# A change to a kernel

A Trainium2 kernel in raw Bass. Each change is traced through the code before it is run; then its result is given, and at the end why.

## The inputs

From the reference program:

~~~python
kernel_name = 'mk_vit_tower_d1_tok_img1024_r4_b16b6e'
~~~

The reference program's inputs, by name, type and shape:

~~~text
x: float32 [32, 3, 224, 224]
L0_tok_W: float32 [256, 588]
L0_tok_b: float32 [256]
L0_attn_wq: float32 [256, 256]
L0_attn_wk: float32 [256, 64]
L0_attn_wv: float32 [256, 64]
L0_attn_wo: float32 [256, 256]
L0_ffn_clip_x: float32 [1]
L0_ffn_clip_down: float32 [1]
L0_ffn_w_gate: float32 [704, 256]
L0_ffn_w_up: float32 [704, 256]
L0_ffn_w_down: float32 [256, 704]
~~~

## The kernel

This version passes the check below. Parts that the changes do not touch are left out, as marked.

~~~python
from contextlib import ExitStack
import numpy as np
import concourse.bass as bass
from concourse import mybir
F32 = mybir.dt.float32
BF16 = mybir.dt.bfloat16
FP16 = mybir.dt.float16
ALU = mybir.AluOpType
ACT = mybir.ActivationFunctionType
AX = mybir.AxisListType
P = 128
IMAGES, CHANNELS, PATCH, GRID = 32, 3, 14, 16
TOKENS = GRID * GRID
TB = TOKENS // P
D = 256
DC = D // P
K_PATCH = CHANNELS * PATCH * PATCH
KC = -(-(K_PATCH + 1) // P)
K_LAST = K_PATCH + 1 - (KC - 1) * P
HEADS, KV, HD = 16, 4, 16
GROUPS = HEADS // KV
QK = HEADS + KV
QKV_COLS = (HEADS + 2 * KV) * HD
I = 704
IM = -(-I // P)
IH = I - (IM - 1) * P
EPS = 1e-5
QMAX = 127.0
ROUND = 1.5 * 2.0 ** 23
MASKED = -1e30
M_UNIT = 64.0
SCALE = HD ** -0.5
UNITS = 12
JOBS_OF_UNITS = [(0, 0), (1, 0), (1, 1)]
# ... lines 35 to 40 stand in the diff
        self.pair, self.offset = pair, offset
        self.known = isinstance(pair, int)
        self.n = 2 * pair + offset
        self.parity = offset % 2
        self.half = pair + offset // 2
# ... lines 46 to 60 left out
def wait(eng, sem, value):
    if isinstance(value, int) and value <= 0:
        return
    eng.wait_ge(sem, value)
JOBS = [("patch", 0), ("patch", 1), ("max_t", 0), ("max_t", 1), ("o_t", 0), ("o_t", 1), ("stack_t", 0), ("on_t", 0),
        ("x_t", 0), ("qkv", 0), ("qkv", 1), ("out", 0)]
ROLE = {"patch": 2, "x_t": 2, "qkv": 2, "max_t": 1, "stack_t": 1, "o_t": -1, "on_t": -1, "out": -1}
PER_IMAGE = {"patch": 2, "x_t": 1, "qkv": 2, "max_t": 2, "stack_t": 3, "o_t": 2, "on_t": 1, "out": 1}
def vit_layer(nc, x_t, w_emb, w_qkv, w_o, w_gate, w_up, w_down, clips, rope, eye, tri, out):
    with ExitStack() as ctx:
        def sem(name):
            return ctx.enter_context(nc.semaphore(name))
# ... lines 73 to 98 stand in the diff
        wo = part(DC * D).rearrange("p (c e) -> p c e", c=DC)
        xn = part(TB * D).rearrange("p (b e) -> p b e", b=TB)
        xn_t = part(DC * TOKENS).rearrange("p (c t) -> p c t", c=DC)
# ... lines 102 to 115 left out
        on = part(TB * D).rearrange("p (b e) -> p b e", b=TB)
        on_t = part(DC * TOKENS).rearrange("p (c t) -> p c t", c=DC)
        xn2 = part(TB * D).rearrange("p (b e) -> p b e", b=TB)
        eye_f = part(P)
        eye_h = part(P, FP16)
        tri_f = part(P)
        tri_b = part(P, BF16)
# ... lines 123 to 133 left out
        sums = part(TB * HEADS).rearrange("p (b h a) -> p b h a", b=TB, a=1)
        gate_n = ffn[:, 0:IM * D].rearrange("p (m e) -> p m e", m=IM)
        up_n = ffn[:, IM * D:2 * IM * D].rearrange("p (m e) -> p m e", m=IM)
        gate_q = ffn[:, 2 * IM * D:5 * IM * D // 2].bitcast(BF16).rearrange("p (m e) -> p m e", m=IM)
        up_q = ffn[:, 5 * IM * D // 2:3 * IM * D].bitcast(BF16).rearrange("p (m e) -> p m e", m=IM)
        down_n = part(DC * I).rearrange("p (c i) -> p c i", c=DC)
        down_q = part(DC * I, BF16).rearrange("p (c i) -> p c i", c=DC)
# ... lines 141 to 159 stand in the diff
        weights_quantised = sem("weights_quantised")
        weights_turned = sem("weights_turned")
        weights_ready = sem("weights_ready")
        xt_loaded = [sem("xt_loaded0"), sem("xt_loaded1")]
        done = {k: sem(f"{k}_done") for k in ROLE}
        read = {k: sem(f"{k}_read") for k in ROLE}
# ... lines 166 to 182 left out
        exp_done = sem("exp_done")
        masked = sem("masked")
        pv_done = sem("pv_done")
        o_copied = sem("o_copied")
        sums_ready = sem("sums_ready")
        h1_stored = sem("h1_stored")
# ... lines 189 to 192 left out
        peak_ready = sem("peak_ready")
        scales = sem("scales")
        peak_spread = sem("peak_spread")
# ... lines 196 to 205 stand in the diff
        up_done = sem("up_done")
# ... lines 207 to 223 stand in the diff
            eng.sem_inc(waits_passed, 1)
        def h_of(img, tb=None):
            if tb is None:
                return h_all[:, bass.ds(img.n * (TB * D), TB * D)]
            return h_all[:, bass.ds(img.n * (TB * D) + tb * D, D)]
        block = ctx.enter_context(nc.Block())
        @block.sync
# ... lines 231 to 258 stand in the diff
            with sp.Fori(2, IMAGES // 2) as i:
                for k in range(2):
                    sp.wait_ge(done["patch"], 4 * i + (2 * k - 2))
                    load_x(k, 2 * i + k)
                    store_h1(2 * i + (k - 4))
# ... lines 264 to 290 stand in the diff
                at = JOBS.index(job)
                back = 2
                while True:
                    turn, place = divmod(at - back, len(JOBS))
                    kind, nth = JOBS[place]
                    img = x + (ROLE[kind] + turn)
                    if img.exists():
                        wait(pe, read[kind], img.n * PER_IMAGE[kind] + (nth + 1))
                        break
                    back += 2
                    if turn < -3:
                        break
                return shared[at % 2]
# ... lines 304 to 309 stand in the diff
                    k = P if c < KC - 1 else K_LAST
                    mm = pe.matmul(b[:, 0:D], xt[z.parity][0:k, c, tb * P:(tb + 1) * P], we[0:k, c, :],
                                   start=(c == 0), stop=(c == KC - 1))
                mm.then_inc(done["patch"], 1)
            def x_turn(x):
# ... lines 315 to 320 stand in the diff
                                          xn[:, tb, c * P:(c + 1) * P], eye_f)
                mm.then_inc(done["x_t"], 1)
            def project(x, tb):
                z = x + 2
                b = take_bank(x, ("qkv", tb))
                pe.wait_ge(read["x_t"], z.n + 1)
                for c in range(DC):
                    mm = pe.matmul(b[:, 0:QKV_COLS], xn_t[:, c, tb * P:(tb + 1) * P], wqkv[:, c, :],
                                   start=(c == 0), stop=(c == DC - 1))
                mm.then_inc(done["qkv"], 1)
            def max_turn(x, tb):
# ... lines 332 to 336 left out
                for g in range(5):
                    mm = pe.transpose(b[:, g * 64:(g + 1) * 64].bitcast(FP16),
                                      max_stack[:, tb, 4 * g:4 * g + 4, :].rearrange("p h k -> p (h k)"), eye_h)
                mm.then_inc(done["max_t"], 1)
            def stack_turn(x, part_):
# ... lines 342 to 356 left out
                mm.then_inc(done["stack_t"], 1)
# ... lines 358 to 390 left out
            def attend(x, g):
# ... lines 392 to 394 left out
                if g % 2 == 0:
                    wait(pe, o_copied, x.n * 2 + (g // 2 - 1))
# ... lines 397 to 399 left out
                for kv in range(KV):
                    pe.matmul(b[32 * kv:32 * kv + 32, cols:cols + TOKENS], v[:, 0, kv, :],
                              probs[:, 4 * (g % 2) + kv, 0:2, :], start=True, stop=False,
                              skip_group_check=True)
                for kv in range(KV):
                    mm = pe.matmul(b[32 * kv:32 * kv + 32, cols + P:cols + TOKENS], v[:, 1, kv, :],
                                   probs[:, 4 * (g % 2) + kv, 2, :], start=False, stop=True,
                                   skip_group_check=True)
                mm.then_inc(pv_done, 1)
            def o_turn(x, tb):
                w = x + -1
                b = take_bank(x, ("o_t", tb))
                if tb == 0:
                    pe.wait_ge(o_copied, w.n * 2 + 2)
                for g in range(GROUPS):
                    mm = pe.transpose(b[:, g * P:(g + 1) * P], o_sb[:, g, tb * P:(tb + 1) * P], eye_f)
                mm.then_inc(done["o_t"], 1)
            def on_turn(x):
                w = x + -1
                b = take_bank(x, ("on_t", 0))
                pe.wait_ge(read["o_t"], w.n * 2 + 2)
                for c in range(DC):
                    for tb in range(TB):
                        mm = pe.transpose(b[:, (c * TB + tb) * P:(c * TB + tb + 1) * P],
                                          on[:, tb, c * P:(c + 1) * P], eye_f)
                mm.then_inc(done["on_t"], 1)
            def out_project(x):
                w = x + -1
                b = take_bank(x, ("out", 0))
                pe.wait_ge(read["on_t"], w.n + 1)
                for tb in range(TB):
                    for c in range(DC):
# ... lines 432 to 459 stand in the diff
                if z:
                    patch(x, 0)
                if w:
                    attend(x + -1, 3)
                for h in range(HEADS):
                    if X:
# ... lines 466 to 495 left out
                    if h == 14 and X:
                        attend(x, 2)
                if y:
# ... lines 499 to 507 stand in the diff
                    for t in range(GTT):
                        o = (c * GTT + t) * 64
# ... lines 510 to 515 stand in the diff
                    slot = m % 3
                    for b, w, freed, signal in ((bank[2 + slot], wg_t, silu_ready, gate_done),
                                                (bank[5 + slot], wu_t, act_ready, up_done)):
                        wait(pe, freed, g * IM + (m - 2))
                        if m < IM - 1:
                            for c in range(DC):
                                mm = pe.matmul(b[:, :], w[:, c, m * P:(m + 1) * P], xs[:, c, :],
                                               start=(c == 0), stop=(c == DC - 1))
                        else:
                            for half in range(2):
                                for c in range(DC):
                                    mm = pe.matmul(b[IH * half:IH * (half + 1), 0:GT // 2], w[:, c, m * P:I],
# ... lines 528 to 554 stand in the diff
            with pe.Fori(1, NG // 2) as i:
                down(2 * i, 0)
                down(2 * i + 1, 1)
        @block.scalar
        def _(act):
            def embedded(x, tb):
# ... lines 561 to 563 left out
                act.activation(h_of(z, tb), shared[JOBS.index(("patch", tb)) % 2][:, 0:D],
                               ACT.Copy).then_inc(read["patch"], 1)
            def x_turned(x):
                z = x + 2
                act.wait_ge(done["x_t"], z.n + 1)
                wait(act, done["qkv"], z.n * 2)
                act.activation(xn_t.rearrange("p c t -> p (c t)"), shared[JOBS.index(("x_t", 0)) % 2][:, :],
                               ACT.Copy).then_inc(read["x_t"], 1)
            def projected(x, tb):
                z = x + 2
                act.wait_ge(done["qkv"], z.n * 2 + (tb + 1))
                if tb == 0:
                    wait(act, rot_a_ready, z.n)
                    wait(act, rot_b_ready, z.n)
                    wait(act, v_ready, z.n)
                act.activation(qkv[:, tb, :], shared[JOBS.index(("qkv", tb)) % 2][:, 0:QKV_COLS], ACT.Copy).then_inc(read["qkv"], 1)
            def values(x):
                y = x + 1
                act.wait_ge(read["qkv"], y.n * 2 + 2)
                wait(act, pv_done, y.n * 4 - 4)
                act.activation(v_aug[y.parity][:, :, :, 0:HD],
                               qkv[:, :, QK * HD:QKV_COLS].rearrange("p b (h d) -> p b h d", h=KV),
                               ACT.Copy).then_inc(v_ready, 1)
            def high(x):
                z = x + 2
                act.wait_ge(qk_ready, z.n + 1)
                wait(act, done["max_t"], z.n * 2)
                wait(act, stack_copied, z.n * 2)
# ... lines 592 to 637 left out
            act.wait_ge(consts_loaded, CONSTS)
            act.activation(small[:, 2:4], small[:, 0:2], ACT.Exp, scale=-1.0).then_inc(sig_ready, 1)
            act.wait_ge(consts_ready, 1)
            def step(x):
# ... lines 642 to 670 left out
                    if h == 15 and z:
                        high(x)
                if y:
# ... lines 674 to 728 stand in the diff
                pool.wait_ge(exp_done, x.n * HEADS + (2 * r + 2))
                fence(pool)
                p = diagonals[:, 4 * (r % 4):4 * (r % 4) + 4, :]
                pool.affine_select(out=p, in_=p, pattern=[[0, 4], [1, P]], compare_op=ALU.is_ge,
                                   fill=0.0, base=0, channel_multiplier=-1).then_inc(masked, 1)
            def rotate(x):
                z = x + 2
                pool.wait_ge(read["qkv"], z.n * 2 + 2)
                wait(pool, qk_ready, z.n)
                for tb in range(TB):
                    op = pool.tensor_tensor(
                        rot_a[:, tb, :, :], qkv[:, tb, 0:QK * HD].rearrange("p (h d) -> p h d", h=QK),
                        rope_s[:, 0, tb:tb + 1, :].to_broadcast([P, QK, HD]), ALU.mult)
                op.then_inc(rot_a_ready, 1)
            def power(ready, n, to, of, signal):
# ... lines 744 to 750 stand in the diff
                for r in range(8):
                    if X:
                        mask(x, r)
# ... lines 754 to 761 left out
            pool.partition_all_reduce(small[:, 5:6], small[:, 4:5], P, bass.bass_isa.ReduceOp.max).then_inc(
                peak_spread, 1)
            pool.wait_ge(act_peak, 1)
            pool.partition_all_reduce(small[:, 9:10], small[:, 8:9], P, bass.bass_isa.ReduceOp.max).then_inc(
                peak_spread, 1)
        @block.vector
        def _(dve):
            steps = [0]
            def link(op):
# ... lines 771 to 816 stand in the diff
                wait(dve, qk_ready, z.n)
                for tb in range(TB):
                    src = qkv[:, tb, 0:QK * HD].rearrange("p (h d) -> p h d", h=QK)
                    for half in range(2):
                        to = slice(8 * half, 8 * half + 8)
                        of = slice(8 - 8 * half, 16 - 8 * half)
                        op = dve.tensor_tensor(rot_b[:, tb, :, to], src[:, :, of],
                                               rope_s[:, 1, tb:tb + 1, to].to_broadcast([P, QK, 8]), ALU.mult)
                op.then_inc(rot_b_ready, 1)
            def add_rotated(x):
                z = x + 2
                dve.wait_ge(rot_b_ready, z.n + 1)
                wait(dve, high_ready, z.n * 2)
                wait(dve, low_ready, z.n)
                wait(dve, stack_copied, z.n * 2)
                dve.wait_ge(rot_a_ready, z.n + 1)
                dve.tensor_tensor(flat(qk), flat(rot_a), flat(rot_b), ALU.add).then_inc(qk_ready, 1)
            def flat(t):
                return t.rearrange("p b h d -> p (b h d)")
            def low(x):
                z = x + 2
                dve.wait_ge(high_ready, z.n * 2 + 1)
                dve.tensor_tensor(max_stack[:, :, 0:HEADS, 16:32], qk[:, :, 0:HEADS, :],
                                  max_stack[:, :, 0:HEADS, 0:16], ALU.subtract).then_inc(low_ready, 1)
            def fill_stack(x):
# ... lines 842 to 844 left out
                wait(dve, done["stack_t"], y.n * 3)
                dve.tensor_copy(stack[:, :, :, 0:32], max_stack).then_inc(stack_copied, 1)
                dve.tensor_tensor(stack[:, :, HEADS:QK, 32:48], qk[:, :, HEADS:QK, :],
                                  max_stack[:, :, HEADS:QK, 0:16], ALU.subtract).then_inc(stack_copied, 1)
            def max_turned(x):
                y = x + 1
                dve.wait_ge(done["max_t"], y.n * 2 + 1)
                wait(dve, unit_scored, y.n * UNITS)
# ... lines 853 to 920 left out
            def peak_of(w):
                dve.wait_ge(rstd2_ready, w.n + 1)
                for tb in range(TB):
                    dve.tensor_scalar(xn2[:, tb, :], h_of(w, tb), mv2[:, tb, 0:1], rstd2s[:, tb:tb + 1],
                                      ALU.subtract, ALU.mult).then_inc(xn2_ready, 1)
# ... lines 926 to 929 left out
                dve.tensor_reduce(peak[:, bass.ds(w.n, 1)], xn2, AX.XY, ALU.max,
                                  apply_absolute_value=True).then_inc(peak_ready, 1)
            def step(x):
# ... lines 933 to 954 left out
                if w:
                    norm2_stats(x)
                if z:
# ... lines 958 to 963 stand in the diff
            dve.wait_ge(peak_spread, 1)
            link(dve.tensor_scalar(small[:, 6:7], small[:, 5:6], small[:, 10:11], None, ALU.mult))
            link(dve.reciprocal(small[:, 7:8], small[:, 6:7]))
            dve.tensor_scalar(gate_scale[:, :], w_scale[:, 0:2 * IM], small[:, 6:7], None, ALU.mult)
# ... lines 968 to 998 stand in the diff
            pass_b(NG - 2, 0)
            pass_b(NG - 1, 1, ahead=False)
            link(dve.engine_nop())
            link(dve.tensor_reduce(small[:, 8:9], peak[:, 0:NG], AX.X, ALU.max))
            dve.engine_nop().then_inc(act_peak, 1)
            dve.wait_ge(peak_spread, 2)
# ... lines 1005 to 1037 stand in the diff
    a = {k: np.asarray(v) for k, v in inputs.items()}
    x, w, b = a["x"], a["L0_tok_W"], a["L0_tok_b"]
    px = x.reshape(IMAGES, CHANNELS, GRID, PATCH, GRID, PATCH).transpose(0, 1, 3, 5, 2, 4)
    px = px.reshape(IMAGES, K_PATCH, TOKENS)
    pad = KC * P - K_PATCH - 1
    px = np.concatenate([px, np.ones((IMAGES, 1, TOKENS), x.dtype), np.zeros((IMAGES, pad, TOKENS), x.dtype)], 1)
    px = px.reshape(IMAGES, KC, P, TOKENS).transpose(0, 2, 1, 3)
    we = np.concatenate([w.T, b[None, :], np.zeros((pad, D), w.dtype)], 0).reshape(KC, P, D).transpose(1, 0, 2)
    def by_rows(m):
        return m.reshape(DC, P, -1).transpose(1, 0, 2)
    wqkv = by_rows(np.concatenate([a["L0_attn_wq"], a["L0_attn_wk"], a["L0_attn_wv"]], 1))
    clips = np.concatenate([a["L0_ffn_clip_x"], a["L0_ffn_clip_down"]])[None, :].repeat(P, 0)
    half = HD // 2
# ... lines 1051 to 1070 left out
~~~

## The check

Each version is built for the chip and then run in the instruction-level simulator with its race detector on. The run must end, and the outputs must be finite and agree with the reference within bounds. A version can fail by a data race, a semaphore race, a deadlock, NaN or inf, wrong values, a read of memory that it has not written, or a refusal by the build. The simulator fills memory that was never written with NaN and refuses most reads of bytes that still belong to an earlier tile.

## Change 1, to the kernel above

~~~diff
--- before.py
+++ after.py
@@ -35,6 +35,9 @@
 GT = 512
 NG = IMAGES * TOKENS // GT
 GTT = GT // P
+BY_SCALAR = (1, 4)
+BY_VECTOR = tuple(m for m in range(IM) if m not in BY_SCALAR)
+QUANTISE_AFTER = {-2: (0,), 31: (1,), 32: (2,)}
 A_COLS = (IM - 1) * GT + GT // 2
 class Image:
     def __init__(self, pair, offset):
@@ -73,26 +76,28 @@
         def sb(name, shape, dt):
             return ctx.enter_context(nc.sbuf_tensor(name, shape, dt))
         act_all = sb("act_all", [P, NG * A_COLS], F32)
-        wg_t = sb("wg_t", [P, DC, I], BF16)
-        wu_t = sb("wu_t", [P, DC, I], BF16)
+        wg_t = sb("wg_t", [P, DC, I], BF16)[:, :, :]
+        wu_t = sb("wu_t", [P, DC, I], BF16)[:, :, :]
         wd_t = sb("wd_t", [P, IM, D], BF16)
         w_scale = sb("w_scale", [P, 2 * IM + DC], F32)
         down_row = sb("down_row", [P, D], F32)
         mean2 = sb("mean2", [P, IMAGES * TB], F32)
         rstd2 = sb("rstd2", [P, IMAGES * TB], F32)
         peak = sb("peak", [P, 32], F32)
-        small = sb("small", [P, 16], F32)
+        small = sb("small", [P, 18], F32)
+        low_bias, round_bias = small[:, 16:17], small[:, 17:18]
         gate_scale = sb("gate_scale", [P, 2 * IM], F32)
         eye_b = sb("eye_b", [P, P], BF16)
         ffn = sb("ffn", [P, 5120], F32)
+        H_AT = NG * A_COLS - IMAGES * TB * D
+        h_all = act_all[:, H_AT:NG * A_COLS]
         at = [0]
         def part(cols, dt=F32, rows=P):
             words = cols if dt == F32 else cols // 2
             view = act_all[0:rows, at[0]:at[0] + words]
             at[0] += words
-            assert at[0] <= NG * A_COLS
+            assert at[0] <= H_AT
             return view if dt == F32 else view.bitcast(dt)
-        h_all = part(IMAGES * TB * D)
         xt = [part(KC * TOKENS).rearrange("p (c t) -> p c t", c=KC) for _ in range(2)]
         we = part(KC * D).rearrange("p (c e) -> p c e", c=KC)
         wqkv = part(DC * QKV_COLS).rearrange("p (c e) -> p c e", c=DC)
@@ -141,19 +146,24 @@
         w_inv = part(2 * IM + DC)
         down_diag = part(DC * P).rearrange("p (c h) -> p c h", c=DC)
         ones = part(P)
-        h_in = [ffn[:, 1024 * k:1024 * (k + 1)].rearrange("p (t e) -> p t e", t=GTT) for k in range(3)]
+        x_buf = [ffn[:, 1024 * k:1024 * (k + 1)].rearrange("p (t e) -> p t e", t=GTT) for k in range(2)]
         xq = ffn[:, 2048:2560].bitcast(BF16).rearrange("p (t e) -> p t e", t=GTT)
         xq_t = [ffn[:, 2560 + 512 * k:3072 + 512 * k].bitcast(BF16).rearrange("p (c t) -> p c t", c=DC)
                 for k in range(2)]
         silu = [ffn[:, 3584 + 512 * k:4096 + 512 * k] for k in range(2)]
-        aq = ffn[:, 3072:3072 + A_COLS // 2].bitcast(BF16)
-        scaled = ffn[:, 4608:5120]
+        h_in = [ffn[:, 1024 * k:1024 * (k + 1)].rearrange("p (t e) -> p t e", t=GTT) for k in range(4)]
+        scaled = ffn[:, 4096:4608]
+        wg_free, wu_free = (w.rearrange("p c i -> p (c i)") for w in (wg_t, wu_t))
+        aq = [wg_free[:, 0:GT], wg_free[:, GT:2 * GT], wu_free[:, 0:GT], wu_free[:, GT:2 * GT],
+              ffn[:, 4608:4608 + GT // 2].bitcast(BF16), wg_free[:, 2 * GT:2 * GT + GT // 2]]
         bank = [ctx.enter_context(nc.psum_tensor(f"bank{k}", [P, 512], F32)) for k in range(8)]
         shared = bank[0:2]
         st_bank = bank[2:4]
         max_bank = bank[4:6]
         o_bank = bank[6:8]
+        emb_loaded = sem("emb_loaded")
         consts_loaded = sem("consts_loaded")
+        ffn_loaded = sem("ffn_loaded")
         waits_passed = sem("waits_passed")
         consts_ready = sem("consts_ready")
         prep = sem("prep")
@@ -196,10 +206,9 @@
         sig_ready = sem("sig_ready")
         x_scale_ready = sem("x_scale_ready")
         h_scale_ready = sem("h_scale_ready")
-        h_loaded = [sem(f"h_loaded{k}") for k in range(3)]
         x_scaled = sem("x_scaled")
-        x_clipped = sem("x_clipped")
         x_rounded = sem("x_rounded")
+        xq_ready = sem("xq_ready")
         xq_turned = sem("xq_turned")
         xq_t_ready = sem("xq_t_ready")
         gate_done = sem("gate_done")
@@ -207,17 +216,17 @@
         silu_ready = sem("silu_ready")
         act_ready = sem("act_ready")
         act_peak = sem("act_peak")
-        g_loaded = [sem(f"g_loaded{k}") for k in range(3)]
+        g_loaded = [sem(f"g_loaded{k}") for k in range(4)]
+        a_rounded = [sem("a_rounded_scalar"), sem("a_rounded_vector")]
         a_clipped = sem("a_clipped")
-        a_shifted = sem("a_shifted")
         aq_ready = sem("aq_ready")
         down_done = sem("down_done")
         down_scaled = sem("down_scaled")
         down_read = sem("down_read")
         y_ready = sem("y_ready")
-        y_stored = sem("y_stored")
-        N_CONSTS = 14
-        CONSTS = 16 * N_CONSTS
+        down_scale_ready = sem("down_scale_ready")
+        y_stored = [sem(f"y_stored{k}") for k in range(4)]
+        CONSTS, FFN_WEIGHTS = 16 * 6, 16 * 7
         out_rows = out.rearrange("b (t p) e -> p b t e", p=P)
         out_grp = out.rearrange("(g a) (t p) e -> p g (a t) e", p=P, a=2)
         def fence(eng):
@@ -231,28 +240,28 @@
         def _(sp):
             def load_x(par, n):
                 sp.dma_start(xt[par], x_t[n]).then_inc(xt_loaded[par], 16)
-            sp.dma_start(we, w_emb).then_inc(consts_loaded, 16)
+            sp.dma_start(we, w_emb).then_inc(emb_loaded, 16)
             load_x(0, 0)
             sp.dma_start(eye_f, eye).then_inc(consts_loaded, 16)
             sp.dma_start(tri_f, tri).then_inc(consts_loaded, 16)
+            sp.dma_start(small[:, 0:2], clips).then_inc(consts_loaded, 16)
+            sp.dma_start(wqkv, w_qkv).then_inc(consts_loaded, 16)
             sp.dma_start(rope_s, rope).then_inc(consts_loaded, 16)
-            sp.dma_start(wqkv, w_qkv).then_inc(consts_loaded, 16)
+            load_x(1, 1)
             sp.dma_start(wo, w_o).then_inc(consts_loaded, 16)
-            sp.dma_start(small[:, 0:2], clips).then_inc(consts_loaded, 16)
-            load_x(1, 1)
             for natural, w in ((gate_n, w_gate), (up_n, w_up)):
                 full = (IM - 1) * P
                 sp.dma_start(natural[:, 0:IM - 1, :],
-                             w[0:full, :].rearrange("(m p) e -> p m e", p=P)).then_inc(consts_loaded, 16)
+                             w[0:full, :].rearrange("(m p) e -> p m e", p=P)).then_inc(ffn_loaded, 16)
                 for half in range(2):
                     sp.dma_start(natural[IH * half:IH * (half + 1), IM - 1, :],
-                                 w[full:I, :]).then_inc(consts_loaded, 16)
+                                 w[full:I, :]).then_inc(ffn_loaded, 16)
             def store_h1(n):
                 sp.wait_ge(read["out"], n + 1)
                 sp.dma_start(out_rows[:, bass.ds(n, 1)] if not isinstance(n, int) else out_rows[:, n:n + 1],
                              h_all[:, bass.ds(n * (TB * D), TB * D)].rearrange("p (a t e) -> p a t e", a=1, t=TB)
                              ).then_inc(h1_stored, 16)
-            sp.dma_start(down_n, w_down.rearrange("(c p) i -> p c i", p=P)).then_inc(consts_loaded, 16)
+            sp.dma_start(down_n, w_down.rearrange("(c p) i -> p c i", p=P)).then_inc(ffn_loaded, 16)
             for n in (2, 3):
                 sp.wait_ge(done["patch"], 2 * (n - 2) + 2)
                 load_x(n % 2, n)
@@ -264,27 +273,29 @@
             for n in range(IMAGES - 4, IMAGES):
                 store_h1(n)
             sp.wait_ge(h1_stored, 16 * IMAGES)
-            sp.wait_ge(peak_ready, IMAGES)
-            for g in range(2):
-                sp.dma_start(h_in[g], out_grp[:, g]).then_inc(h_loaded[g], 16)
-            with sp.Fori(1, NG // 2) as i:
-                for k in range(2):
-                    sp.wait_ge(x_rounded, 2 * i + (k - 1))
-                    sp.dma_start(h_in[k], out_grp[:, 2 * i + k]).then_inc(h_loaded[k], 16)
             sp.wait_ge(act_ready, IM * NG)
-            sp.wait_ge(x_rounded, NG)
-            def load_g(slot, g):
+            sp.wait_ge(xq_t_ready, NG)
+            def load_g(g, slot):
                 sp.dma_start(h_in[slot], out_grp[:, g]).then_inc(g_loaded[slot], 16)
-            for g in range(2):
+            def store_g(turn, slot, load=True):
+                g = 4 * turn + slot
+                sp.wait_ge(y_ready, g + 1)
+                sp.dma_start(out_grp[:, g], h_in[slot]).then_inc(y_stored[slot], 16)
+                if load:
+                    other = (slot + 2) % 4
+                    sp.wait_ge(y_stored[other], 16 * (turn if slot < 2 else turn + 1))
+                    load_g(g + 2, other)
+            for g in range(4):
                 load_g(g, g)
-            for g in range(NG):
-                if g + 2 < NG:
-                    if g >= 1:
-                        sp.wait_ge(y_stored, 16 * g)
-                    load_g((g + 2) % 3, g + 2)
-                sp.wait_ge(y_ready, g + 1)
-                sp.dma_start(out_grp[:, g], h_in[g % 3]).then_inc(y_stored, 16)
-            sp.wait_ge(y_stored, 16 * NG)
+            for g in range(4):
+                store_g(0, g, load=(g >= 2))
+            with sp.Fori(1, NG // 4 - 1) as i:
+                for slot in range(4):
+                    store_g(i, slot)
+            for slot in range(4):
+                store_g(NG // 4 - 1, slot, load=(slot < 2))
+            for slot in range(4):
+                sp.wait_ge(y_stored[slot], 16 * (NG // 4))
         @block.tensor
         def _(pe):
             def take_bank(x, job):
@@ -304,6 +315,8 @@
             def patch(x, tb):
                 z = x + 2
                 b = take_bank(x, ("patch", tb))
+                if x.known and z.n == 0 and tb == 0:
+                    pe.wait_ge(emb_loaded, 16)
                 if tb == 0:
                     pe.wait_ge(xt_loaded[z.parity], z.half * 16 + 16)
                 for c in range(KC):
@@ -315,6 +328,8 @@
                 z = x + 2
                 b = take_bank(x, ("x_t", 0))
                 pe.wait_ge(xn_ready, z.n + 1)
+                if x.known and z.n == 0:
+                    pe.wait_ge(consts_ready, 1)
                 for c in range(DC):
                     for tb in range(TB):
                         mm = pe.transpose(b[:, (c * TB + tb) * P:(c * TB + tb + 1) * P],
@@ -432,28 +447,6 @@
                         mm = pe.matmul(b[:, tb * D:(tb + 1) * D], on_t[:, c, tb * P:(tb + 1) * P], wo[:, c, :],
                                        start=(c == 0), stop=(c == DC - 1))
                 mm.then_inc(done["out"], 1)
-            pe.wait_ge(consts_ready, 1)
-            pe.wait_ge(weights_quantised, 1)
-            for k, q in enumerate((gate_q, up_q)):
-                for c in range(DC):
-                    for m in range(IM):
-                        rows = P if m < IM - 1 else IH
-                        pe.transpose(bank[2 * k + c][:, m * 64:m * 64 + rows // 2].bitcast(BF16),
-                                     q[0:rows, m, c * P:(c + 1) * P], eye_b[0:rows, 0:rows])
-            for m in range(IM):
-                for c in range(DC):
-                    at_ = ((m % 4) * DC + c) * 64
-                    b = bank[4 + m // 4]
-                    if m < IM - 1:
-                        pe.transpose(b[:, at_:at_ + 64].bitcast(BF16), down_q[:, c, m * P:(m + 1) * P], eye_b[:, :])
-                    else:
-                        for half in range(2):
-                            pe.transpose(b[IH * half:IH * half + IH, at_:at_ + 64].bitcast(BF16),
-                                         down_q[:, c, m * P:I], eye_b[:, :])
-            for c in range(DC):
-                mm = pe.matmul(bank[6][:, c * P:(c + 1) * P], ones, down_diag[:, c, :], start=True, stop=True)
-            mm.then_inc(weights_turned, 1)
-            pe.wait_ge(weights_ready, 1)
             def step(x):
                 z, y, w = (x + 2).exists(), (x + 1).exists(), (x + -1).exists()
                 X = x.exists()
@@ -499,9 +492,33 @@
                     stack_turn(x, 1)
                     stack_turn(x, 2)
             over_images(pe, step)
-            pe.wait_ge(read["out"], IMAGES)
-            def gate_up(g, k):
-                pe.wait_ge(x_rounded, g + 1)
+            for done_ in ("out", "stack_t"):
+                pe.wait_ge(read[done_], IMAGES * PER_IMAGE[done_])
+            pe.wait_ge(exp_done, IMAGES * HEADS)
+            pe.wait_ge(o_copied, IMAGES * 2)
+            pe.wait_ge(weights_quantised, 1)
+            for k, q in enumerate((gate_q, up_q)):
+                for c in range(DC):
+                    for m in range(IM):
+                        rows = P if m < IM - 1 else IH
+                        pe.transpose(bank[2 * k + c][:, m * 64:m * 64 + rows // 2].bitcast(BF16),
+                                     q[0:rows, m, c * P:(c + 1) * P], eye_b[0:rows, 0:rows])
+            for m in range(IM):
+                for c in range(DC):
+                    at_ = ((m % 4) * DC + c) * 64
+                    b = bank[4 + m // 4]
+                    if m < IM - 1:
+                        pe.transpose(b[:, at_:at_ + 64].bitcast(BF16), down_q[:, c, m * P:(m + 1) * P], eye_b[:, :])
+                    else:
+                        for half in range(2):
+                            pe.transpose(b[IH * half:IH * half + IH, at_:at_ + 64].bitcast(BF16),
+                                         down_q[:, c, m * P:I], eye_b[:, :])
+            for c in range(DC):
+                mm = pe.matmul(bank[6][:, c * P:(c + 1) * P], ones, down_diag[:, c, :], start=True, stop=True)
+            mm.then_inc(weights_turned, 1)
+            pe.wait_ge(weights_ready, 1)
+            def turn_x(g, k):
+                pe.wait_ge(xq_ready, g + 1)
                 if not isinstance(g, int) or g >= 2:
                     pe.wait_ge(xq_t_ready, g - 1)
                 for c in range(DC):
@@ -510,6 +527,7 @@
                         mm = pe.transpose(bank[k][:, o:o + 64].bitcast(BF16), xq[:, t, c * P:(c + 1) * P],
                                           eye_b[:, :])
                 mm.then_inc(xq_turned, 1)
+            def gate_up(g, k, ahead=True):
                 pe.wait_ge(xq_t_ready, g + 1)
                 xs = xq_t[k]
                 for m in range(IM):
@@ -528,27 +546,32 @@
                                                    xs[:, c, half * (GT // 2):(half + 1) * (GT // 2)],
                                                    start=(c == 0), stop=(c == DC - 1))
                         mm.then_inc(signal, 1)
+                    if m == 3 and ahead:
+                        turn_x(g + 1, 1 - k)
+            turn_x(0, 0)
             gate_up(0, 0)
             gate_up(1, 1)
-            with pe.Fori(1, NG // 2) as i:
+            with pe.Fori(1, NG // 2 - 1) as i:
                 gate_up(2 * i, 0)
                 gate_up(2 * i + 1, 1)
+            gate_up(NG - 2, 0)
+            gate_up(NG - 1, 1, ahead=False)
             pe.wait_ge(act_ready, IM * NG)
             pe.wait_ge(silu_ready, IM * NG)
             def down(g, k):
                 if not isinstance(g, int) or g >= 2:
-                    pe.wait_ge(down_read, (g - 1) * GTT)
+                    pe.wait_ge(down_scaled, (g - 1) * 2)
                 for m in range(IM):
                     pe.wait_ge(aq_ready, g * IM + (m + 1))
                     for t in range(GTT):
-                        b = bank[4 * k + t]
+                        b = bank[2 * k + t // 2][:, (t % 2) * D:(t % 2 + 1) * D]
                         if m < IM - 1:
-                            lhs, rhs = aq[:, m * GT + t * P:m * GT + (t + 1) * P], wd_t[:, m, :]
+                            lhs, rhs = aq[m][:, t * P:(t + 1) * P], wd_t[:, m, :]
                         else:
                             rows = slice(IH * (t // 2), IH * (t // 2) + IH)
-                            o = m * GT + (t % 2) * P
-                            lhs, rhs = aq[rows, o:o + P], wd_t[rows, m, :]
-                        mm = pe.matmul(b[:, 0:D], lhs, rhs, start=(m == 0), stop=(m == IM - 1))
+                            lhs, rhs = aq[m][rows, (t % 2) * P:(t % 2 + 1) * P], wd_t[rows, m, :]
+                        mm = pe.matmul(b, lhs, rhs, start=(m == 0 and t % 2 == 0), stop=(m == IM - 1),
+                                       skip_group_check=True)
                     mm.then_inc(down_done, 1)
             down(0, 0)
             down(1, 1)
@@ -674,55 +697,85 @@
                     stacked(x, 1)
                     stacked(x, 2)
             over_images(act, step)
+            act.wait_ge(weights_turned, 1)
+            for k, t in enumerate((wg_t, wu_t)):
+                for c in range(DC):
+                    act.activation(t[:, c, :], bank[2 * k + c][:, 0:I // 2].bitcast(BF16), ACT.Copy)
+            act.activation(wd_t[:, 0:4, :].rearrange("p m h -> p (m h)"), bank[4][:, :].bitcast(BF16), ACT.Copy)
+            act.activation(wd_t[:, 4:6, :].rearrange("p m h -> p (m h)"), bank[5][:, 0:256].bitcast(BF16),
+                           ACT.Copy)
+            act.activation(down_row[:, :], bank[6][:, 0:D], ACT.Copy).then_inc(weights_ready, 1)
             act.wait_ge(x_scale_ready, 1)
-            def scale_group(half, k, first):
-                act.wait_ge(h_loaded[k], half * 16 + 16)
+            def scale_group(half, k):
+                g = 2 * half + k
+                if not isinstance(g, int) or g >= 2:
+                    act.wait_ge(xq_ready, g - 1)
                 fence(act)
                 for t in range(GTT):
-                    tile_ = (2 * half + k) * GTT + t
-                    act.activation(h_in[k][:, t, :], h_in[k][:, t, :], ACT.Identity,
+                    tile_ = g * GTT + t
+                    act.activation(x_buf[k][:, t, :], h_all[:, bass.ds(tile_ * D, D)], ACT.Identity,
                                    bias=mean2[:, bass.ds(tile_, 1)], scale=rstd2[:, bass.ds(tile_, 1)]
                                    ).then_inc(x_scaled, 1)
+            def clip_below(g, k):
+                act.wait_ge(x_rounded, g + 1)
+                wait(act, xq_turned, g)
+                act.activation(xq, x_buf[k], ACT.Relu, bias=low_bias).then_inc(xq_ready, 1)
             def turned(g, k):
                 act.wait_ge(xq_turned, g + 1)
                 if not isinstance(g, int) or g >= 2:
                     act.wait_ge(up_done, (g - 1) * IM)
                 act.activation(xq_t[k].rearrange("p c t -> p (c t)"), bank[k][:, :].bitcast(BF16),
-                               ACT.Copy).then_inc(xq_t_ready, 1)
-            def gates(g):
+                               ACT.Copy, bias=-(QMAX + 1.0)).then_inc(xq_t_ready, 1)
+            def pass_b(half, k, ahead=2):
+                g = 2 * half + k
                 for m in range(IM):
                     cols = GT if m < IM - 1 else GT // 2
                     act.wait_ge(gate_done, g * IM + (m + 1))
                     wait(act, act_ready, g * IM + (m - 1))
                     act.activation(silu[m % 2][:, 0:cols], bank[2 + m % 3][:, 0:cols], ACT.Silu,
                                    scale=gate_scale[:, m:m + 1]).then_inc(silu_ready, 1)
-            def pass_b(half, k, ahead=True):
-                g = 2 * half + k
-                turned(g, k)
-                if ahead:
-                    scale_group(half + (k + 1) // 2, (k + 1) % 2, False)
-                gates(g)
-            scale_group(0, 0, True)
+                    if m == 1 and ahead >= 1:
+                        clip_below(g + 1, 1 - k)
+                    if m == 4 and ahead >= 1:
+                        turned(g + 1, 1 - k)
+                if ahead >= 2:
+                    scale_group(half + 1, k)
+            scale_group(0, 0)
+            scale_group(0, 1)
+            clip_below(0, 0)
+            turned(0, 0)
             pass_b(0, 0)
             pass_b(0, 1)
             with act.Fori(1, NG // 2 - 1) as i:
                 pass_b(i, 0)
                 pass_b(i, 1)
-            pass_b(NG // 2 - 1, 0)
-            pass_b(NG // 2 - 1, 1, ahead=False)
-            def round_down(g):
+            pass_b(NG // 2 - 1, 0, ahead=1)
+            pass_b(NG // 2 - 1, 1, ahead=0)
+            def scale_and_round(g, m):
+                cols = GT if m < IM - 1 else GT // 2
+                a = act_all[:, bass.ds(g * A_COLS + m * GT, cols)]
+                act.activation(a, a, ACT.Identity, bias=round_bias, scale=small[:, 13:14]).then_inc(
+                    a_rounded[0], 1)
+            def lower(g, m):
+                cols = GT if m < IM - 1 else GT // 2
+                act.wait_ge(a_clipped, g * IM + (m + 1))
+                if not isinstance(g, int) or g >= 1:
+                    act.wait_ge(down_done, g * IM + (m + 1 - IM))
+                fence(act)
+                act.activation(aq[m][:, 0:cols], act_all[:, bass.ds(g * A_COLS + m * GT, cols)],
+                               ACT.Copy, bias=-ROUND).then_inc(aq_ready, 1)
+            def pass_c(g, ahead=True):
                 for m in range(IM):
-                    cols = GT if m < IM - 1 else GT // 2
-                    act.wait_ge(a_shifted, g * IM + (m + 1))
-                    if not isinstance(g, int) or g >= 1:
-                        act.wait_ge(down_done, g * IM + (m + 1 - IM))
-                    fence(act)
-                    act.activation(aq[:, m * GT:m * GT + cols],
-                                   act_all[:, bass.ds(g * A_COLS + m * GT, cols)],
-                                   ACT.Copy, bias=-ROUND).then_inc(aq_ready, 1)
-            round_down(0)
-            with act.Fori(1, NG) as g:
-                round_down(g)
+                    lower(g, m)
+                    if ahead and m in BY_SCALAR:
+                        scale_and_round(g + 1, m)
+            act.wait_ge(down_scale_ready, 1)
+            for m in BY_SCALAR:
+                scale_and_round(0, m)
+            pass_c(0)
+            with act.Fori(1, NG - 1) as g:
+                pass_c(g)
+            pass_c(NG - 1, ahead=False)
         @block.gpsimd
         def _(pool):
             def mask(x, r):
@@ -744,7 +797,6 @@
                 pool.wait_ge(ready, n + 1)
                 pool.tensor_tensor(to, of, neg_half, ALU.pow).then_inc(signal, 1)
             pool.wait_ge(consts_ready, 1)
-            pool.wait_ge(weights_ready, 1)
             def step(x):
                 z, w = (x + 2), (x + -1)
                 X = x.exists()
@@ -771,46 +823,41 @@
                 steps[0] += 1
                 op.then_inc(prep, 1)
                 dve.wait_ge(prep, steps[0])
-            dve.wait_ge(consts_loaded, CONSTS)
-            dve.tensor_copy(eye_b[:, :], eye_f)
-            dve.tensor_copy(eye_h, eye_f)
-            dve.tensor_copy(tri_b, tri_f)
             dve.memset(ones, 1.0)
             dve.memset(neg_half, -0.5)
+            dve.memset(low_bias, QMAX + 1.0 - ROUND)
+            dve.memset(round_bias, ROUND)
             link(dve.memset(stack.rearrange("p b h k -> p (b h k)"), 0.0))
             dve.memset(stack[:, :, HEADS:QK, 48:49], -M_UNIT)
             for k in range(2):
                 link(dve.memset(v_aug[k].rearrange("p b h d -> p (b h d)"), 0.0))
                 link(dve.memset(v_aug[k][:, :, :, HD:HD + 1], 1.0))
+            dve.wait_ge(consts_loaded, CONSTS)
+            dve.tensor_copy(eye_b[:, :], eye_f)
+            dve.tensor_copy(eye_h, eye_f)
+            link(dve.tensor_copy(tri_b, tri_f))
             dve.engine_nop().then_inc(consts_ready, 1)
             dve.wait_ge(sig_ready, 1)
             link(dve.tensor_scalar(small[:, 6:8], small[:, 2:4], 1.0, QMAX, ALU.add, ALU.mult))
             link(dve.reciprocal(small[:, 10:12], small[:, 6:8]))
-            for k, natural in enumerate((gate_n, up_n)):
-                dve.tensor_reduce(w_scale[:, IM * k:IM * (k + 1)], natural, AX.X, ALU.max,
-                                  apply_absolute_value=True)
-            link(dve.tensor_reduce(w_scale[:, 2 * IM:2 * IM + DC], down_n, AX.X, ALU.max,
-                                   apply_absolute_value=True))
-            link(dve.tensor_scalar(w_scale[:, :], w_scale[:, :], 1.0 / QMAX, None, ALU.mult))
-            link(dve.reciprocal(w_inv, w_scale[:, :]))
-            for k, (natural, q, tiles) in enumerate(((gate_n, gate_q, IM), (up_n, up_q, IM), (down_n, down_q, DC))):
+            FFN = ((gate_n, gate_q, IM), (up_n, up_q, IM), (down_n, down_q, DC))
+            def quantise_weights(k):
+                natural, q, tiles = FFN[k]
+                dve.wait_ge(ffn_loaded, FFN_WEIGHTS)
+                of = slice(IM * k, IM * k + tiles)
+                link(dve.tensor_reduce(w_scale[:, of], natural, AX.X, ALU.max, apply_absolute_value=True))
+                link(dve.tensor_scalar(w_scale[:, of], w_scale[:, of], 1.0 / QMAX, None, ALU.mult))
+                link(dve.reciprocal(w_inv[:, of], w_scale[:, of]))
                 for m in range(tiles):
                     op = dve.tensor_scalar(natural[:, m, :], natural[:, m, :], w_inv[:, IM * k + m:IM * k + m + 1],
                                            ROUND, ALU.mult, ALU.add)
                 link(op)
                 link(dve.tensor_scalar(q, natural, ROUND, QMAX, ALU.subtract, ALU.min))
-            for c in range(DC):
-                op = dve.tensor_scalar(down_diag[:, c, :], eye_f, w_scale[:, 2 * IM + c:2 * IM + c + 1], None,
-                                       ALU.mult)
-            op.then_inc(weights_quantised, 1)
-            dve.wait_ge(weights_turned, 1)
-            for k, t in enumerate((wg_t, wu_t)):
-                for c in range(DC):
-                    dve.tensor_copy(t[:, c, :], bank[2 * k + c][:, 0:I // 2].bitcast(BF16))
-            dve.tensor_copy(wd_t[:, 0:4, :].rearrange("p m h -> p (m h)"), bank[4][:, :].bitcast(BF16))
-            dve.tensor_copy(wd_t[:, 4:6, :].rearrange("p m h -> p (m h)"), bank[5][:, 0:256].bitcast(BF16))
-            link(dve.tensor_copy(down_row[:, :], bank[6][:, 0:D]))
-            dve.engine_nop().then_inc(weights_ready, 1)
+                if k == 2:
+                    for c in range(DC):
+                        op = dve.tensor_scalar(down_diag[:, c, :], eye_f, w_scale[:, 2 * IM + c:2 * IM + c + 1],
+                                               None, ALU.mult)
+                    op.then_inc(weights_quantised, 1)
             def rotate(x):
                 z = x + 2
                 dve.wait_ge(read["qkv"], z.n * 2 + 2)
@@ -958,6 +1005,9 @@
                     low(x)
                 if w:
                     peak_of(x + -1)
+                if x.known and x.n in QUANTISE_AFTER:
+                    for k in QUANTISE_AFTER[x.n]:
+                        quantise_weights(k)
             over_images(dve, step)
             dve.wait_ge(peak_ready, IMAGES)
             dve.tensor_reduce(small[:, 4:5], peak[:, 0:IMAGES], AX.X, ALU.max).then_inc(scales, 1)
@@ -968,31 +1018,28 @@
             link(dve.tensor_scalar(rstd2[:, :], rstd2[:, :], small[:, 7:8], None, ALU.mult))
             link(dve.scalar_tensor_tensor(mean2[:, :], mean2[:, :], -1.0, rstd2[:, :], ALU.mult, ALU.mult))
             dve.engine_nop().then_inc(x_scale_ready, 1)
-            def quantise_x(g, k):
+            def round_x(g, k):
                 dve.wait_ge(x_scaled, g * GTT + GTT)
-                dve.tensor_scalar(h_in[k], h_in[k], QMAX, -QMAX - 1.0, ALU.min, ALU.max).then_inc(x_clipped, 1)
-                dve.wait_ge(x_clipped, g + 1)
-                wait(dve, xq_turned, g)
-                dve.tensor_scalar(xq, h_in[k], ROUND, ROUND, ALU.add, ALU.subtract).then_inc(x_rounded, 1)
-            def products(g):
-                for m in range(IM):
-                    cols = GT if m < IM - 1 else GT // 2
-                    dve.wait_ge(up_done, g * IM + (m + 1))
-                    dve.wait_ge(silu_ready, g * IM + (m + 1))
-                    dve.scalar_tensor_tensor(act_all[:, bass.ds(g * A_COLS + m * GT, cols)],
-                                             bank[5 + m % 3][:, 0:cols], gate_scale[:, IM + m:IM + m + 1],
-                                             silu[m % 2][:, 0:cols], ALU.mult, ALU.mult).then_inc(act_ready, 1)
+                dve.tensor_scalar(x_buf[k], x_buf[k], ROUND, ROUND + QMAX, ALU.add, ALU.min).then_inc(x_rounded, 1)
+            def product(g, m):
+                cols = GT if m < IM - 1 else GT // 2
+                dve.wait_ge(up_done, g * IM + (m + 1))
+                dve.wait_ge(silu_ready, g * IM + (m + 1))
+                dve.scalar_tensor_tensor(act_all[:, bass.ds(g * A_COLS + m * GT, cols)],
+                                         bank[5 + m % 3][:, 0:cols], gate_scale[:, IM + m:IM + m + 1],
+                                         silu[m % 2][:, 0:cols], ALU.mult, ALU.mult).then_inc(act_ready, 1)
             def act_peak_of(g):
                 dve.wait_ge(act_ready, g * IM + IM)
                 fence(dve)
                 dve.tensor_reduce(peak[:, bass.ds(g, 1)], act_all[:, bass.ds(g * A_COLS, A_COLS)], AX.X,
                                   ALU.max, apply_absolute_value=True)
             def pass_b(g, k, ahead=True):
-                products(g)
                 if ahead:
-                    quantise_x(g + 1, 1 - k)
+                    round_x(g + 1, 1 - k)
+                for m in range(IM):
+                    product(g, m)
                 act_peak_of(g)
-            quantise_x(0, 0)
+            round_x(0, 0)
             with dve.Fori(0, NG // 2 - 1) as i:
                 pass_b(2 * i, 0)
                 pass_b(2 * i + 1, 1)
@@ -1005,33 +1052,55 @@
             link(dve.tensor_scalar(small[:, 12:13], small[:, 9:10], small[:, 11:12], None, ALU.mult))
             link(dve.reciprocal(small[:, 13:14], small[:, 12:13]))
             link(dve.tensor_scalar(down_row[:, :], down_row[:, :], small[:, 12:13], None, ALU.mult))
-            def quantise_act(g, m):
+            dve.engine_nop().then_inc(down_scale_ready, 1)
+            def round_act(g, m):
                 cols = GT if m < IM - 1 else GT // 2
                 a = act_all[:, bass.ds(g * A_COLS + m * GT, cols)]
-                dve.tensor_scalar(a, a, small[:, 13:14], QMAX, ALU.mult, ALU.min).then_inc(a_clipped, 1)
-                dve.wait_ge(a_clipped, g * IM + (m + 1))
-                dve.tensor_scalar(a, a, -QMAX - 1.0, ROUND, ALU.max, ALU.add).then_inc(a_shifted, 1)
-            def add_down(half3, g, t, slot, k):
+                dve.tensor_scalar(a, a, small[:, 13:14], ROUND, ALU.mult, ALU.add).then_inc(a_rounded[1], 1)
+            def clip_act(g, m):
+                cols = GT if m < IM - 1 else GT // 2
+                a = act_all[:, bass.ds(g * A_COLS + m * GT, cols)]
+                which = 0 if m in BY_SCALAR else 1
+                mine = BY_SCALAR if m in BY_SCALAR else BY_VECTOR
+                dve.wait_ge(a_rounded[which], g * len(mine) + (mine.index(m) + 1))
+                dve.tensor_scalar(a, a, ROUND + QMAX, ROUND - QMAX - 1.0, ALU.min, ALU.max).then_inc(a_clipped, 1)
+            def add_down(g, slot, t2):
+                k = slot % 2
                 dve.wait_ge(down_done, g * IM + IM)
-                if not isinstance(g, int) or g * GTT + t >= 1:
-                    dve.wait_ge(down_read, g * GTT + t)
-                dve.tensor_tensor(scaled[:, 0:D], bank[4 * k + t][:, 0:D], down_row[:, :], ALU.mult).then_inc(
-                    down_scaled, 1)
-                dve.wait_ge(down_scaled, g * GTT + (t + 1))
-                if t == 0:
-                    dve.wait_ge(g_loaded[slot], 16 * (g // 3) + 16)
-                op = dve.tensor_tensor(h_in[slot][:, t, :], h_in[slot][:, t, :], scaled[:, 0:D], ALU.add)
+                if not isinstance(g, int) or g * 2 + t2 >= 1:
+                    dve.wait_ge(down_read, g * 2 + t2)
+                dve.tensor_tensor(scaled.rearrange("p (a e) -> p a e", a=2),
+                                  bank[2 * k + t2][:, :].rearrange("p (a e) -> p a e", a=2),
+                                  down_row[:, :].rearrange("p (a e) -> p a e", a=1).to_broadcast([P, 2, D]),
+                                  ALU.mult).then_inc(down_scaled, 1)
+                if t2 == 0:
+                    dve.wait_ge(g_loaded[slot], 16 * (g // 4) + 16 if isinstance(g, int) else 16 * turn_of[0] + 16)
+                dve.wait_ge(down_scaled, g * 2 + (t2 + 1))
+                y = h_in[slot][:, 2 * t2:2 * t2 + 2, :]
+                op = dve.tensor_tensor(y, y, scaled.rearrange("p (a e) -> p a e", a=2), ALU.add)
                 op.then_inc(down_read, 1)
-                if t == GTT - 1:
-                    dve.wait_ge(down_read, g * GTT + (t + 1))
-                    dve.engine_nop().then_inc(y_ready, 1)
-            for g in range(NG + 1):
-                for m in range(IM):
-                    if g < NG:
-                        quantise_act(g, m)
-                if g >= 1:
-                    for t in range(GTT):
-                        add_down(None, g - 1, t, (g - 1) % 3, (g - 1) % 2)
+            def pass_c(turn, slot, ahead=True):
+                g = 4 * turn + slot
+                turn_of[0] = turn
+                if ahead:
+                    for m in BY_VECTOR:
+                        round_act(g + 1, m)
+                    for m in range(IM):
+                        clip_act(g + 1, m)
+                for t2 in range(2):
+                    add_down(g, slot, t2)
+                dve.wait_ge(down_read, g * 2 + 2)
+                dve.engine_nop().then_inc(y_ready, 1)
+            turn_of = [0]
+            for m in BY_VECTOR:
+                round_act(0, m)
+            for m in range(IM):
+                clip_act(0, m)
+            with dve.Fori(0, NG // 4 - 1) as i:
+                for slot in range(4):
+                    pass_c(i, slot)
+            for slot in range(4):
+                pass_c(NG // 4 - 1, slot, ahead=(slot < 3))
 def kernel(**inputs):
     import concourse.bacc as _bacc
     from concourse.bass_utils import run_bass_kernel_spmd as _run
~~~

### Trace

1. Hunks in order.
- Constants: `BY_SCALAR`, `BY_VECTOR` = (0,2,3,5), `QUANTISE_AFTER`.
- Buffers: `wg_t`/`wu_t` become views and `small` grows to 18 columns. `h_all` moves to the tail of `act_all`, with parts bounded by `H_AT`.
- `ffn` map: two `x_buf`, four `h_in`, moved `scaled`, and `aq` as six pieces in `wg_t`, `wu_t` and `ffn`.
- Semaphores: `emb_loaded`, `ffn_loaded`, `xq_ready`, `a_rounded`, `down_scale_ready` and `y_stored[4]` are new. `h_loaded`, `x_clipped` and `a_shifted` are gone.
- SP: reordered loads, no `h_in` load in pass B, four-slot load/store in pass C.
- PE: weight transposes moved after the images, `turn_x` split out, down-projection packed two groups to a bank.
- ACT: weight copies, `scale_group` from `h_all`, `clip_below`, shared pass C rounding.
- Pool: the `weights_ready` wait is removed.
- DVE: weight quantisation spread over steps, `round_x`, `round_act`/`clip_act`, two-tile `add_down`.

2. Sizes. NG = 16 and A_COLS = 5*512+256 = 2816, so `act_all` is 45056 words. `h_all` is 32*2*256 = 16384, so `H_AT` = 28672. The old bound was 16384 + parts <= 45056, which gives the same 28672 for the parts. `small` adds 8 bytes. Nothing new to run out of.

3. Load counts. `consts_loaded` receives eye, tri, clips, wqkv, rope and wo: six, 96. `ffn_loaded` receives 3 + 3 + 1 = 7, 112. `we` has `emb_loaded`, waited in the first `patch`. PE first uses `eye_f` in `x_turn` for z.n = 0, behind `consts_ready`. `low_bias` and `round_bias` are set before that nop, and ACT waits `consts_ready`. Counts close.

4. Quantisation. Slices are 0:6, 6:12 and 12:14 of `w_scale`. k=2 also builds `down_diag` and increments `weights_quantised`. The bodies run only if steps -2, 31 and 32 are known. `over_images` is left out; `x.known` for the ends is consistent with a peeled prologue and epilogue. PE waits `weights_quantised` only after its own image steps, so DVE can reach step 32. No cycle.

5. Banks for the moved transposes. PE waits the last `out` and `stack_t` reads, `exp_done` 512 and `o_copied` 64. `on_turn` had waited `read["o_t"]`, which covers bank 0. ACT then copies banks 0 to 6 and its last copy increments `weights_ready`; PE waits for it before reusing banks. PSUM closes here.

6. Pass B pipeline, g=0. ACT scales groups 0 and 1, DVE rounds 0, ACT `clip_below(0,0)` and PE `turn_x(0,0)`. In `gate_up(0)` after m=3, PE waits `xq_ready` 2. ACT gives it after silu m=1, needing `x_rounded` 2, which DVE issues before its products. ACT's silu m=4 comes after that clip, so no cycle forms. At g=15 nothing runs ahead. `scale_group(g)` waits `xq_ready >= g-1`, so `x_buf[k]` has been consumed.

7. Values in pass B. x+ROUND is capped at ROUND+127; Relu with bias 128-ROUND gives 0..255, exact in bf16. `turned` subtracts 128, giving -128..127. The constants stay below 2^24. Correct.

8. Do products overwrite unread h? `scale_group` reads words 28672+1024g'. `product(g)` writes up to 2816(g+1). At g=9 it ends at 28160, before `h_all`. At g=10 it ends at 30976 and covers groups 0 to 2, already scaled. At g=15 it reaches 45056 and covers group 15, which ACT scaled at the end of pass 13. DVE waits `x_scaled` and `silu_ready`. The ACT reader closes.

9. Who else reads `h_all`? `store_h1(n)` issues a DMA from `h_all[n*512:(n+1)*512]` with `.then_inc(h1_stored, 16)`. Is the DMA's read ordered before the product's write? The only printed wait is `sp.wait_ge(h1_stored, 16 * IMAGES)` on SP. In the old code, SP then loaded `h_in` with `h_loaded[k]`, ACT waited that in `scale_group`, and DVE waited `x_scaled`. That chain carried "stores finished" to DVE.

10. The new SP code after the wait is `sp.wait_ge(act_ready, IM * NG)`, which requires every product to be done already. SP increments nothing between `h1_stored` and that wait. `scale_group` waits only `xq_ready`, and `x_scale_ready` comes from DVE itself. `round_x` waits `x_scaled`; `product` waits `up_done` and `silu_ready`. None descends from `h1_stored`. The earlier `xt_loaded` increments do not help either, since `load_x` does not wait for a store's completion. The Trainium skill's DMA page says nothing orders DMAs but the completion semaphore, so issue order on SP proves nothing.

11. Concrete pair: the store of image 31 reads words 28672+15872 = 44544 up to 45056. `product(15, m)` starts at 42240; m=4 writes 44288:44800 and m=5 writes 44800:45056. Both overlap it. Images 0 to 5 meet `product(10)` likewise. A hidden wait in the unchanged Pool or DVE lines could add an edge, but the printed pass B contains none and nothing before the change required one. The gap in time is long, so the values would probably be right, yet the order is missing.

12. Pass C slots. `store_g(1,0)`: g=4, load 6 into slot 2, waits `y_stored[2]` 16. `store_g(0,2)`: load 4 into slot 0 after 16. Turn 3 loads 14 and 15 only. The final count is 64 per slot. `h_in` covers `xq_t` and `silu[0]`, and `act_ready` 96 ends their readers. Closes.

13. Pass C compute. In each bank, t even has `start` at m=0 and t odd overwrites onto cleared bits, as the Trainium skill's PSUM page allows for disjoint columns. The m=5 row halves go to different banks. PE waits `down_scaled` (g-1)*2, both halves of g-2. ACT's `lower(g,m)` waits the read of m in g-1. `clip_act(g+1,4)` needs ACT past `lower(g,4)`, which depends on PE at g-1 only, so there is no cycle. `a_rounded` counts are 2 and 4 per group, matching the indices.

14. The one fault found is the lost edge from the h1 stores to the products that now reuse `h_all`. It exists on every schedule as an unordered read and write. Everything else closes, deadlock included. The forecast is a data race between the `store_h1` DMA reads and the DVE products, from g=10 on, with some doubt because parts are left out and the accesses lie far apart in time.

Verdict before the run: it fails with a data race (chance of passing: 30 in 100).

### Result

The version failed with a data race.

~~~text
RaceCondition: Single-core race (core 0)
WRITE(act_all) without proper synchronization with prior op READ(act_all) that updates h1_stored to 448, but this WRITE only waited on h1_stored >= 432. The prior op is SDMA packets on HWDGE queue of SP (qSPDynamicHW) engines 0,1,2,3,4,5,6,7,8,9,10,11,12,13,14,15 (#73 on engine 0).
Prior Instruction I-130 :  SP DMACopy out=[dt.float32@out_set:R[SP_tmp_120][[256, 128], [32768, 2], [1, 256]], R64[SP_bcreg1_lo:SP_bcreg1_hi]] in=[dt.float32@act_all_set:R[SP_tmp_128][[45056, 128], [256, 2], [1, 256]], R64[SP_bcreg1_lo:SP_bcreg1_hi]] queue=qSPDynamicHW mode=Copy oob_is_err=True cce_op=AluOpType.bypass single_packet=False ant_dge_precooked=True  update:S[h1_stored]+=16
Current Instruction I-4995 : DVE TensorScalarPtr wait:S[silu_ready]>=91 out=[dt.float32@act_all_set+42240:[[45056, 128], [1, 512]]] in=[dt.float32@bank5_set:[[512, 128], [1, 512]], dt.float32@gate_scale_set+6:[[12, 128], [1, 1]], dt.float32@ffn_set+3584:[[5120, 128], [1, 512]]] op0=AluOpType.mult reverse0=False op1=AluOpType.mult reverse1=False apply_transpose=False is_tensor_scalar_addr=False is_scalar_tensor_tensor=True is_tensor_tensor_scan=False negate_second_output=False  update:S[act_ready]++1
~~~

## Trying a fix

Steps 9 to 11 found it: the prior read is `store_h1(27)`, raising `h1_stored` to 448; the write at 42240 is `product(15, 0)`, covered only to 432. DVE can itself wait for 512, once, before its first product: SP passes nothing on before `act_ready`.

~~~diff
--- before.py
+++ after.py
@@ -1040,4 +1040,5 @@
                     product(g, m)
                 act_peak_of(g)
+            dve.wait_ge(h1_stored, 16 * IMAGES)
             round_x(0, 0)
             with dve.Fori(0, NG // 2 - 1) as i:
~~~

All 32 stores add 16 each, so 512 means every read of `h_all` has ended before any product writes there, for all groups. The stores need only `read["out"]`, which the image steps supply before this point, so no cycle forms and no later increment disturbs the count. The remaining risk is a second fault in pass B or pass C that this race stopped the run from reaching. Chance of passing: 84 in 100.

The patched version passed the check.

The run confirms that the wait for 512 removes the race and that no second fault was hidden; the patched version was not run on a chip. It cures the fault, but gives up the overlap of late stores with `round_x(0, 0)` and the products below group 10, which never touch `h_all`. A wait between `round_x(0, 0)` and the loop should serve too. "The stores need only `read["out"]`" is false: in SP's loop they also sit behind waits on `done["patch"]`, which the image steps supply too. The lines that raise `read["out"]` are left out, so the claim that no cycle forms rested on them until the run. "512 means every read of `h_all` has ended" is false as well: it covers the reads of the stores only, and the reads by `scale_group` go on during pass B and are ordered by `x_scaled` and `silu_ready`. "SP passes nothing on before `act_ready`" holds only after the wait on `h1_stored`, and the wait need not stand before the first product: the first product without cover is `product(15, 0)`.

## Why change 1 failed

The rule comes from the Trainium skill's DMA page: only the full completion count shows that a transfer is over. Before the change, the SP wait for all stores stood ahead of the `h_in` loads, and `h_loaded` and `x_scaled` carried that order through ACT to the DVE.

The partial cover likely comes from `load_x(1, 31)`, which SP issues after `store_h1(26)` and before `store_h1(27)`. Within one ring a later packet's write comes after an earlier packet's read, so that load's `xt_loaded` covers the reads of images 0 to 26. PE waits for it and likely passes the order on. After the later stores SP issues no load that the products wait for.

On a chip the store would probably have ended long before group 15, but nothing guarantees it; harm is not run.

The trace in hindsight. Steps 9 and 10 decided it by following the lost chain. Step 10's "The earlier `xt_loaded` increments do not help either" is false: a load need not wait for a store's completion, since ring order puts its write after the earlier reads. Its "issue order on SP proves nothing" is false for that reason too. "None descends from `h1_stored`" is too strong for the same reason: the message credits the DVE with the stores of images 0 to 26. Step 11 is false in "Images 0 to 5 meet `product(10)` likewise": that product ends at 30976, which is 2304 words into `h_all`, so it touches images 0 to 4, and those stores are covered. Step 14's "from g=10 on" is false too: `product(14)` ends at 42240, inside image 26, so the first uncovered overlap is at g=15. Step 4 rested on the left-out `over_images`. The run of the patched version shows no further fault behind this one.

To carry over. When a change drops a reload that stood between a buffer's DMA stores and its later overwrite, check that the overwriting engine is still ordered after the stores' reads, whether by their completion count or by the completion of a later transfer behind them in the same rings, since the removed load's semaphore may have carried that order.
